# A change to a kernel

A Trainium2 kernel in raw Bass. Each change is traced through the code before it is run; then its result is given, and at the end why.

## The inputs

From the reference program:

~~~python
kernel_name = 'mk_flamingo_gated_d1_seqx_r4_7100e9'
~~~

The reference program's inputs, by name, type and shape:

~~~text
x: float32 [32, 112, 256]
ctx_1024: float32 [32, 375, 256]
g_xattn: float32 [1]
g_ffn: float32 [1]
L0_xattn_wq: float32 [256, 256]
L0_xattn_bq: float32 [256]
L0_xattn_wk: float32 [256, 256]
L0_xattn_bk: float32 [256]
L0_xattn_wv: float32 [256, 256]
L0_xattn_bv: float32 [256]
L0_xattn_wo: float32 [256, 256]
L0_xattn_bo: float32 [256]
L0_ffn_router_w: float32 [256, 8]
L0_ffn_w1: float32 [256, 1024]
L0_ffn_b1: float32 [1024]
L0_ffn_w2: float32 [1024, 256]
L0_ffn_b2: float32 [256]
~~~

## The kernel

This version passes the check below. Parts that the changes do not touch are left out, as marked.

~~~python
from contextlib import ExitStack
import concourse.bass as bass
from concourse import mybir
F32 = mybir.dt.float32
F32R = mybir.dt.float32r
ALU = mybir.AluOpType
ACT = mybir.ActivationFunctionType
AX = mybir.AxisListType
NB, SQ, D = 32, 112, 256
SK = 375
SKP = SK + 1
NH, DH = 16, 16
NPAIR = NH // 2
FF, NE = 1024, 8
GB = 2
NG = NB // GB
TOK = GB * SQ
DC = D // 128
FC = FF // 128
KC, KN = 3, SK // 3
SCALE = float(DH) ** -0.5
EPS = 1e-5
LAG = 4
LAST_PAIR = NB - GB
RING = 4
VW = DH + 1
HR = 3
W_PART = 512
def stages(text):
    out = []
    for word in text.split():
        word, _, late = word.replace("-", "+-").partition("+")
        name, _, i = word.partition(".")
        out.append((name, int(i or 0), int(late or 0)))
    return out
ORDER = [stages(text) for text in (
    """st.5+1 dh.0+2 s.11+1 n2+1 dn.0+2 st.6+1 wo+1 x2n+2 st.7+1 s.12+1 st.8+1 dh.1+2 st.9+1 dn.1+2 kd.0+1
       x2t s.13+1 st.10+1 s.14+1 kd.1+1 ql+1 k.0 k.1 s.15+1 st.11+1 lo.0 rt pv.0+1 pv.1+1 xn rx rw.0 rw.1
       pv.2+1 mt cl+1 pv.3+1 rw.2 rw.3 s.0 up.0 m s.1 up.1 s.2 up.2 lo.1 s.3 au+1 up.3 s.4 up.4 lo.2 s.5
       kd.0 up.5 s.6 lo.3 lo.4 up.6 s.7 xl n1 ct s.8 up.7 s.9 v.2+1 ct-1 st.0 s.10 st.1 kd.1 s.11 rw.4 v.0
       s.12 lo.5 xt s.13 v.1 cl st.2 s.14 st.3 v.2 lo.6 rw.5 st.4 s.15 ol+1 rw.6 q.0 st.5 s.0-1 st.6 q.1""",
    """mt st.7+1 s.1 st.8+1 s.2 k.0 st.9+1 st.10+1 s.3 k.1 st.11+1 pv.0+1 pv.1+1 pv.2+1 l1-1 pv.3+1 m s.4
       au+1 rw.7+1 s.5 st.0 v.0 n2+1 s.6 st.1 s.7 v.1 st.2 st.3 s.8 s.9 n1 wo+1 st.4 s.10 qs+1 lo.7+1 xb+2""")]
SPECIAL = {k: stages(text) for k, text in (
    (-3, """"""),
    (-2, """zp zq zr ld.3 zi wk ld.2 zh cx wq l1 xn tg ld.1 wv k.0 k.1 xt ct v.0 bo ka.0 ld.0 l1-2 q.0 ld.5 q.1
       xn-2 xt-2 ld.4 ld.6 v.1 w.0 v.2"""),
    (-1, """k.0 l1-3 ct v.0 wl xn-3 lw.0 k.1 q.0-1"""),
    (0, """s.0 s.1 cl+3 q.1 s.2 zy v.1+1 s.3 s.4 s.5 on+1 s.6 v.2+1 s.7 s.8 k.0 s.9 s.10 k.1 s.11 ld.7 qs+2 v.0
       s.12 ct xl s.13 v.1 w.1 s.14 s.15 kd.1+2 ql+1 v.2 cl+2 s.0-1"""),
    (1, """mt zo s.1 s.2 kd.0+2 v.0 zv s.3 s.4 v.1 kd.1+2 ct s.5 xt-1 s.6 st.0 xb+2 on+1 st.1 s.7 cl+2 wr k.0
       st.2 s.8 qs+1 lw.1 s.9 st.3 k.1 st.4 kd.0+1 s.10 q.0-1 cl+1 st.5 s.11 m q.1-1 s.12 st.6 w.2 lw.2 pv.0
       ct-1 s.13 st.7 s.14 st.8 s.15 v.2"""),
    (2, """mt pv.1+1 on+1 s.0 s.1 pv.2+1 s.2 s.3 st.9+1 st.10+1 s.4 s.5 kd.1+2 ql+1 st.11+1 s.6 cl+1 st.0 s.7
       st.1 s.8 st.2 s.9 pv.3+1 w.3 au+1 s.10 s.11 st.3 v.0 s.12 st.4 s.13 v.1 st.5 s.14 st.6 s.15 k.0 w.4
       s.0-1"""),
    (3, """mt kd.1+2 s.1 m+1 st.7+1 k.1+1 lw.3 st.8+1 v.2+1 st.9+1 kd.0+2 s.2 s.3 n1+1 xl+1 pv.0+1 st.10+1
       st.11+1 s.4 pv.1+1 w.5 st.0 st.1 s.5 s.6 pv.2+1 pv.3+1 n2+1 ct au+1 lw.4 st.2 s.7 s.8 k.0 st.3 st.4
       cl+1 on+1 n1 k.1 st.5 w.6 s.9 s.10 st.6 pv.0 qs+1 wo+1 s.11 n2 m lw.5 v.0 wo st.7 s.12 st.8 pv.1 s.13
       st.9 x2n+1 v.1 s.14 kd.0+1 s.15 st.10 kd.1+1 lw.6 v.2 st.11 x2t-1 s.0-1 pv.2 pv.3 w.7"""),
    (4, """mt lo.0 l1 s.1 up.0 s.2 up.1 rt lo.1 lo.2 ql+1 s.3 up.2 au+1 s.4 up.3 lo.3 up.4 s.5 s.6 k.0 lo.4 k.1
       s.7 s.8 lw.7 kd.0+1 n1 up.5 up.6 ct s.9 up.7 kd.1+1 s.10 v.0 st.0 xn s.11 st.1 n2 s.12 v.1 st.2 lo.5
       s.13 rx st.3 s.14 xt xb+3 st.4 xl pv.0 m s.15 st.5 st.6 s.0-1 q.0 q.1 lo.6"""),
    (5, """mt cl+2 st.7+1 s.1 st.8+1 k.0 s.2 rw.0+1 lo.7+1 st.9+1 st.10+1 rw.1+1 l1-1 rw.2+1 rw.3+1 k.1 s.3 ct
       st.11+1 kd.0+1 kd.1+1 cl+1 pv.1+1 pv.2+1 pv.3+1 s.4 au+1 v.2+1 s.5 st.0 st.1 s.6 v.0 m s.7 st.2 s.8
       st.3 rw.4+1 wo+1 st.4 qs+1 n1 rw.5+1 rw.6+1 s.9 xb+2 v.1 rw.7+1 s.10"""),
# ... lines 67 to 76 left out
FIRST, LAST = -3, NB + LAG - 1
BATCH = {"k": 2, "v": 2, "q": GB, "wo": -2, "up": -LAG, "dh": -LAG, "dn": -LAG}
def order_of(k):
    return SPECIAL.get(k, ORDER[k % GB])
# ... lines 81 to 95 left out
BANKS = bank_plan()
class At:
    def __init__(self, it, k):
        self.it, self.k = it, k
        self.j = k % GB
        self.ring = k % RING
        self.par = k % 2
        self.gpar = (k // GB) % 2
        self.gquad = (k // GB) % 4
        self.order = order_of(k)
        self.exists = not isinstance(it, int) or 0 <= k < NB
    def shift(self, d):
        return At(self.it, self.k + d)
    def count(self, per, off=0):
        return self.it * (8 * per) + self.k * per + off
    def group(self, per=1, off=0):
        return self.it * (8 // GB * per) + (self.k // GB) * per + off
def past(value):
    return not isinstance(value, int) or value > 0
def held(engine, passed, *waits):
    for s, v in waits:
        if past(v):
            engine.wait_ge(s, v)
            engine.sem_inc(passed, 1)
def build(nc, x, ctxT, g_xattn, g_ffn, wq, bq, wk, bk, wv, bv, wo, bo, wr, w1, b1, w2, b2, out):
    with ExitStack() as ctx:
        def sb(name, shape, dt=F32):
            return ctx.enter_context(nc.sbuf_tensor(name, shape, dt))
        def ps(name):
            return ctx.enter_context(nc.psum_tensor(name, [128, 512], F32))
        def sem(name):
            return ctx.enter_context(nc.semaphore(name))
        WQ = [sb("WQ_HI", [128, DC, D], F32R), sb("WQ_LO", [128, DC, D], F32R)]
        WK = [sb("WK_HI", [128, DC, D], F32R), sb("WK_LO", [128, DC, D], F32R)]
        WV = [sb("WV_HI", [128, DC, D], F32R), sb("WV_LO", [128, DC, D], F32R)]
        WO = sb("WO", [128, DC, D])
        WR = sb("WR", [128, DC, NE])
# ... lines 133 to 135 left out
        BQ = sb("BQ", [128, DC])
        BK = sb("BK", [128, DC])
        B1 = sb("B1", [128, FC])
        BV = sb("BV", [KN, D])
        BO = sb("BO", [SQ, D])
        B2 = sb("B2", [SQ, D])
        GATE = sb("GATE", [128, 2])
        TG = sb("TG", [128, 2])
        IDENT = sb("IDENT", [128, 128])
        MHALF = sb("MHALF", [SQ, GB])
        X = sb("X", [SQ, 4, GB, D])
        CTRAW = sb("CTRAW", [128, DC, SK])
        CT = [sb("CT_HI", [128, 2, DC, SKP], F32R), sb("CT_LO", [128, 2, DC, SKP], F32R)]
# ... lines 149 to 152 left out
        XN = sb("XN", [SQ, GB, D])
        XT = [sb("XT_HI", [128, DC, TOK], F32R), sb("XT_LO", [128, DC, TOK], F32R)]
        QHI = sb("QHI", [128, DC, TOK], F32R)
        QLO = sb("QLO", [128, DC, TOK], F32R)
        QS = sb("QS", [128, 2, 2, NPAIR, TOK], F32R)
        KHI = sb("KHI", [128, DC, SKP], F32R)
        KLO = sb("KLO", [128, DC, SKP], F32R)
        KS = sb("KS", [128, RING, NPAIR, SKP], F32R)
        VA = sb("VA", [KN, RING, KC, NH, VW])
        NEGM = sb("NEGM", [SQ, 2, NH])
        MHI = sb("MHI", [NH, SQ], F32R)
        MLO = sb("MLO", [NH, SQ], F32R)
        PROBS = sb("PROBS", [128, KC * NH * SQ])
        AU = sb("AU", [128, 4 * SQ])
        RINV = sb("RINV", [SQ, 4, 4])
        AN = sb("AN", [SQ, 4, 4, DH])
        ANT = sb("ANT", [128, DC, SQ])
# ... lines 170 to 174 left out
        HG = sb("HG", [128, HR, TOK])
        HT = [sb("HT_HI", [128, FC, TOK], F32R), sb("HT_LO", [128, FC, TOK], F32R)]
        LG = sb("LG", [SQ, GB, NE])
        SORTED = sb("SORTED", [SQ, GB, NE])
        DIFF = sb("DIFF", [SQ, GB, NE])
        ER = sb("ER", [SQ, GB, NE])
        ZR = sb("ZR", [SQ, 4, GB])
        PR = sb("PR", [SQ, GB, 2])
        WN = sb("WN", [SQ, GB, 2])
        WS = sb("WS", [SQ, GB])
        WT = sb("WT", [SQ, GB])
        QD = nc.dram_tensor("q_parts", (2, 2, 64, DC * TOK), F32, kind="Internal").ap()
        S_BANK = [ps("S0"), ps("S1")]
        T_BANK = [ps("T0"), ps("T1")]
        P_BANK = [ps("P0"), ps("P1")]
        OT = ps("OT")
        TR = ps("TR")
        sp_passed = sem("sp_passed")
# ... lines 193 to 196 left out
        wq_loaded = sem("wq_loaded")
        w_loaded = sem("w_loaded")
# ... lines 199 to 202 left out
        w_split = sem("w_split")
        bias_loaded = sem("bias_loaded")
        proj_loaded = sem("proj_loaded")
        rest_loaded = sem("rest_loaded")
        x_loaded = [sem("x_loaded0"), sem("x_loaded1")]
        ct_loaded = sem("ct_loaded")
        ct_hi_done = sem("ct_hi_done")
        ct_lo_done = sem("ct_lo_done")
        pads_zeroed = sem("pads_zeroed")
        qs_low_zeroed = sem("qs_low_zeroed")
        qs_high_zeroed = sem("qs_high_zeroed")
# ... lines 214 to 217 left out
        ones_done = sem("ones_done")
        tanh_done = sem("tanh_done")
        bo_done = sem("bo_done")
        ident_done = sem("ident_done")
# ... lines 222 to 231 left out
        qhi_done = sem("qhi_done")
        qlo_done = sem("qlo_done")
        qs_loaded = sem("qs_loaded")
# ... lines 235 to 239 left out
        qhi_stored = sem("qhi_stored")
        qlo_stored = sem("qlo_stored")
        v_ready = sem("v_ready")
        v_done = sem("v_done")
# ... lines 244 to 251 left out
        pv_done = sem("pv_done")
# ... lines 253 to 257 left out
        ant_done = sem("ant_done")
        wo_ready = sem("wo_ready")
# ... lines 260 to 289 left out
        QS_LOADS = 3 * 2
        N_PROJ = 1 + 2
        N_REST = 1 + 2 + 1 + 4
        TURNED = TR[:, 0:DC * TOK].rearrange("p (c n) -> p c n", c=DC)
        B2W = XN[:, 0, :]
        PT = PROBS[:, :].rearrange("p (k n) -> p k n", k=KC)
        def raw(first, chunks, width):
            return PROBS[:, first:first + chunks * width].rearrange("p (c n) -> p c n", c=chunks)
        THIRD = NH * SQ
        WK_IN, WV_IN, WQ_IN = raw(0, DC, D), raw(THIRD, DC, D), raw(2 * THIRD, DC, D)
        W_IN = HG[:, :, :].rearrange("p r n -> p (r n)")[:, 0:W_PART]
        def w_part(i):
            if i < 4:
                c, n = i % 2, slice(W_PART * (i // 2), W_PART * (i // 2 + 1))
                return w1[c * 128:(c + 1) * 128, n], W_IN, W1[0][:, c, n], W1[1][:, c, n]
            c = slice(2 * (i - 4), 2 * (i - 3))
            return (w2[c.start * 128:c.stop * 128].rearrange("(c p) n -> p c n", p=128),
                    W_IN.rearrange("p (c n) -> p c n", c=2), W2[0][:, c, :], W2[1][:, c, :])
        def head(h):
            return 2 * NPAIR // DC * (h // 2 % DC) + 2 * (h // 2 // DC) + h % 2
        def move_k(engine, b, high):
            for p in (0, 2, 1, 3):
                slots = KS[32 if high else 0:96 if high else 32, b.ring, DC * p:DC * (p + 1), :]
                part = (KHI if high else KLO)[32 * p:32 * p + 32, :, :].rearrange("p c n -> p (c n)").bitcast(F32)
                if high:
                    part = part.unsqueeze(1).to_broadcast([32, 2, DC * SKP])
                engine.dma_start(slots.rearrange("p c n -> p (c n)").bitcast(F32),
                                 part).then_inc(khi_moved if high else klo_moved, 16)
        SPLIT = {"wk": (WK_IN, WK, wk_loaded, wk_split), "wq": (WQ_IN, WQ, wq_loaded, wq_split),
                 "wv": (WV_IN, WV, wv_loaded, wv_split)}
        LOW_ON_DVE = ("wk", "wq")
        block = ctx.enter_context(nc.Block())
        def run(engine, step):
            for k in range(FIRST, LAST + 1):
                step(At(0, k))
        @block.sync
        def _(sp):
            def load(dst, src, loaded):
                sp.dma_start(dst, src).then_inc(loaded, 16)
            def at(first, n):
                return slice(first, first + n) if isinstance(first, int) else bass.ds(sp.snap(first), n)
            def stack_q(g):
                for hh in range(2):
                    for first, step, part in ((DH * hh, 1, 0), (32 + 2 * DH * hh, 2, 0), (33 + 2 * DH * hh, 2, 1)):
                        sp.dma_start(QS[first:first + step * DH:step, g.gpar, hh, :, :].rearrange(
                                         "r (p c) n -> r p (c n)", c=DC).bitcast(F32),
                                     QD[part, hh].rearrange("(p r) n -> r p n", p=4)).then_inc(qs_loaded, 16)
            def step(now):
                for op, i, late in now.order:
# ... lines 339 to 341 left out
                    if op == "ld":
                        if i == 0:
                            load(X[:, 0, :, :], x[0:GB].rearrange("j q d -> q j d"), x_loaded[0])
                        if i == 1:
                            load(WQ_IN, wq.rearrange("(c p) n -> p c n", p=128), wq_loaded)
# ... lines 347 to 355 left out
                        if i == 6:
                            load(BV[:, :], bv.partition_broadcast(KN), proj_loaded)
# ... lines 358 to 361 left out
                    if op == "lw":
                        src, raw_in, _, _ = w_part(i)
                        if i:
                            sp.wait_ge(w_split, 2 * i)
                        load(raw_in, src, w_loaded)
                    if op == "wl":
# ... lines 368 to 371 left out
                        for i in range(2):
                            for c in range(DC):
                                load(WO[64 * i + 32 * c:64 * i + 32 * c + 32, :, :],
                                     wo[128 * c + 32 * i:128 * c + 32 * i + 96].rearrange("(k r) n -> r k n", r=32)[:, 0:3:2, :],
                                     rest_loaded)
# ... lines 377 to 382 left out
                    if op == "ql" and nxt.exists:
# ... lines 384 to 390 left out
                        stack_q(nxt)
# ... lines 392 to 399 left out
                    if op == "qs" and ng.exists:
                        held(sp, sp_passed, (qs_loaded, ng.group(QS_LOADS * 16)), (qhi_done, ng.group(DC, DC)))
                        for hh in range(2):
                            sp.dma_start(QD[0, hh], QHI[64 * hh:64 * hh + 64, :, :].rearrange(
                                "p c n -> p (c n)").bitcast(F32)).then_inc(qhi_stored, 16)
                        held(sp, sp_passed, (qlo_done, ng.group(DC, DC)))
                        for hh in range(2):
                            sp.dma_start(QD[1, hh], QLO[64 * hh:64 * hh + 64, :, :].rearrange(
                                "p c n -> p (c n)").bitcast(F32)).then_inc(qlo_stored, 16)
# ... lines 409 to 419 left out
        def _(pool):
            latest = [(ident_done, 2)]
            def rstd(mv, ve, res, ve_sem, res_sem, n):
                pool.tensor_scalar(ve[:, :], mv[:, :, 1], EPS, None, ALU.add).then_inc(ve_sem, 1)
                pool.wait_ge(ve_sem, n)
                pool.tensor_tensor(res[:, :], ve[:, :], MHALF[:, :], ALU.pow).then_inc(res_sem, 1)
                latest[0] = (res_sem, n)
            def step(now):
                for op, i, late in now.order:
# ... lines 429 to 452 left out
                    if op == "w":
# ... lines 454 to 457 left out
                    if op == "bo":
                        pool.wait_ge(tanh_done, 1)
                        pool.wait_ge(rest_loaded, 16 * N_REST)
# ... lines 461 to 463 left out
                    if op == "ct" and b.shift(3).exists:
# ... lines 465 to 467 left out
                        pool.tensor_copy(CT[0][:, n3.par, :, 0:SK], CTRAW[:, :, :]).then_inc(ct_hi_done, 1)
# ... lines 469 to 472 left out
                    if op == "on":
                        slot = b.k + 1
                        pool.wait_ge(*latest[0])
                        pool.memset(KS[96:98, slot, :, :].bitcast(F32), 1.0).then_inc(ones_done, 1)
                        pool.wait_ge(ones_done, slot + 1)
# ... lines 478 to 511 left out
        def _(act):
            def step(now):
                for stage in now.order:
# ... lines 515 to 527 left out
                    if op == "ka":
                        act.wait_ge(khi_done if i == 0 else klo_done, nn.count(2, 2))
                        move_k(act, nn, i == 0)
                    if op == "cx":
                        act.wait_ge(ct_loaded, 16)
                        act.activation(CT[0][:, 0, :, 0:SK], CTRAW[:, :, :], ACT.Copy).then_inc(ct_hi_done, 1)
                    if op == "tg":
# ... lines 535 to 572 left out
                    if op == "au" and prv.exists:
                        act.wait_ge(pv_done, prv.count(4, 4))
                        if past(prv.count(1)):
                            act.wait_ge(ot_turned, prv.count(1))
                        act.activation(AU[:, :], OT[:, 0:4 * SQ], ACT.Copy).then_inc(au_done, 1)
                    if op == "n2" and pp2.exists:
                        act.wait_ge(an_turned, pp2.count(1, 1))
                        if past(pp2.count(1)):
                            act.wait_ge(wo_ready, pp2.count(1))
                        act.activation(ANT[:, :, :], TR[:, 0:DC * SQ].rearrange("p (c q) -> p c q", c=DC),
                                       ACT.Copy).then_inc(ant_done, 1)
# ... lines 584 to 603 left out
        def _(dve):
            def step(now):
                for stage in now.order:
# ... lines 607 to 616 left out
                    if op == "zo":
# ... lines 618 to 629 left out
                    if op == "wr":
# ... lines 631 to 666 left out
                    if op == "v" and nn.exists:
                        dve.wait_ge(v_ready, nn.count(3, i + 1))
                        if i == 0 and past(nn.count(4, -12)):
                            dve.wait_ge(pv_done, nn.count(4, -12))
                        dve.tensor_tensor(VA[:, nn.ring, i, :, 0:DH],
                                          bank[0:KN, 0:D].rearrange("p (h d) -> p h d", h=NH),
                                          BV[:, :].rearrange("p (h d) -> p h d", h=NH), ALU.add).then_inc(v_done, 1)
# ... lines 674 to 782 left out
        def _(pe):
            last = {0: [], 1: [], "TR": []}
            def take(bank, read_sem, value):
                for s, n in last[bank]:
                    pe.wait_ge(s, n)
                last[bank] = [(read_sem, value)]
            def exact(out, lhs, rhs, chunks=range(DC), first=0, last=DC - 1):
                for c in chunks:
                    for n, (a, w) in enumerate(((0, 0), (0, 1), (1, 0))):
                        mm = pe.matmul(out, lhs(a, c), rhs(w, c), start=(c == first and n == 0),
                                       stop=(c == last and n == 2))
                return mm
            def step(now):
                for stage in now.order:
# ... lines 797 to 801 left out
                    if op == "mt" and prv.exists:
# ... lines 803 to 819 left out
                    if op == "st" and prv.exists:
                        pp, k = i // KC, i % KC
                        if i == 0:
                            if prv.k < RING:
                                pe.wait_ge(ones_done, prv.k + 1)
# ... lines 825 to 834 left out
                    if op == "pv" and prv.exists:
# ... lines 836 to 843 left out
                        for k in range(KC):
                            for j in range(4):
                                h = 4 * i + j
                                mm = pe.matmul(OT[32 * j:32 * j + VW, i * SQ:(i + 1) * SQ],
                                               VA[:, prv.ring, k, head(h), :], PT[0:KN, k, h * SQ:(h + 1) * SQ],
                                               start=(k == 0), stop=(k == KC - 1))
                        mm.then_inc(pv_done, 1)
                    if op == "n1" and pp2.exists:
                        take("TR", an_done, pp2.count(1, 1))
                        pe.wait_ge(au_done, pp2.count(1, 1))
                        for s in range(4):
                            mm = pe.transpose(TR[0:SQ, s * 128:(s + 1) * 128], AU[:, s * SQ:(s + 1) * SQ],
                                              IDENT[:, :])
                        mm.then_inc(ot_turned, 1)
                    if op == "n2" and pp2.exists:
                        take("TR", ant_done, pp2.count(1, 1))
# ... lines 860 to 865 left out
                    if op == "wo" and pp2.exists:
                        take(p, x1_done, pp2.count(1, 1))
                        pe.wait_ge(ant_done, pp2.count(1, 1))
                        if pp2.k == 0:
                            pe.wait_ge(rest_loaded, 16 * N_REST)
                        for c in range(DC):
                            mm = pe.matmul(P_BANK[p][0:SQ, 0:D], ANT[:, c, :], WO[:, c, :],
                                           start=(c == 0), stop=(c == DC - 1))
                        mm.then_inc(wo_ready, 1)
# ... lines 875 to 954 left out
def kernel(**inputs):
# ... lines 956 to 958 left out
    def columns(v):
        return np.ascontiguousarray(np.reshape(v, (-1, 128)).T)
    def heads_apart(w):
        return np.ascontiguousarray(w.reshape(-1, DC, 4, 2, DH).transpose(0, 1, 3, 2, 4).reshape(w.shape))
# ... lines 963 to 984 left out
    aps = {n: nc.dram_tensor(f"in_{n}", v.shape, mybir.dt.from_np(v.dtype), kind="ExternalInput").ap()
           for n, v in laid.items()}
    out = nc.dram_tensor("out_y", (NB, SQ, D), F32, kind="ExternalOutput").ap()
# ... lines 988 to 991 left out
~~~

## The check

Each version is built for the chip and then run in the instruction-level simulator with its race detector on. The run must end, and the outputs must be finite and agree with the reference within bounds. A version can fail by a data race, a semaphore race, a deadlock, NaN or inf, wrong values, a read of memory that it has not written, or a refusal by the build. The simulator fills memory that was never written with NaN and refuses most reads of bytes that still belong to an earlier tile.

## Change 1, to the kernel above

~~~diff
--- before.py
+++ after.py
@@ -23,8 +23,11 @@
 LAG = 4
 LAST_PAIR = NB - GB
 RING = 4
+VRING = 3
 VW = DH + 1
+AUP = 3 * 32 + VW
 HR = 3
+HOT = 6
 W_PART = 512
 def stages(text):
     out = []
@@ -36,34 +39,34 @@
 ORDER = [stages(text) for text in (
     """st.5+1 dh.0+2 s.11+1 n2+1 dn.0+2 st.6+1 wo+1 x2n+2 st.7+1 s.12+1 st.8+1 dh.1+2 st.9+1 dn.1+2 kd.0+1
        x2t s.13+1 st.10+1 s.14+1 kd.1+1 ql+1 k.0 k.1 s.15+1 st.11+1 lo.0 rt pv.0+1 pv.1+1 xn rx rw.0 rw.1
-       pv.2+1 mt cl+1 pv.3+1 rw.2 rw.3 s.0 up.0 m s.1 up.1 s.2 up.2 lo.1 s.3 au+1 up.3 s.4 up.4 lo.2 s.5
-       kd.0 up.5 s.6 lo.3 lo.4 up.6 s.7 xl n1 ct s.8 up.7 s.9 v.2+1 ct-1 st.0 s.10 st.1 kd.1 s.11 rw.4 v.0
-       s.12 lo.5 xt s.13 v.1 cl st.2 s.14 st.3 v.2 lo.6 rw.5 st.4 s.15 ol+1 rw.6 q.0 st.5 s.0-1 st.6 q.1""",
+       pv.2+1 mt cl+1 pv.3+1 rw.2 rw.3 s.0 v.0+1 up.0 m s.1 v.1+1 up.1 s.2 up.2 lo.1 s.3 au+1 up.3 s.4 up.4 lo.2 s.5
+       kd.0 up.5 s.6 lo.3 lo.4 up.6 s.7 xl n1 s.8 up.7 s.9 v.2+1 ct st.0 s.10 st.1 kd.1 s.11 rw.4
+       s.12 lo.5 xt s.13 st.2 s.14 st.3 lo.6 rw.5 st.4 s.15 ol+1 rw.6 q.0 st.5 s.0-1 st.6 q.1""",
     """mt st.7+1 s.1 st.8+1 s.2 k.0 st.9+1 st.10+1 s.3 k.1 st.11+1 pv.0+1 pv.1+1 pv.2+1 l1-1 pv.3+1 m s.4
-       au+1 rw.7+1 s.5 st.0 v.0 n2+1 s.6 st.1 s.7 v.1 st.2 st.3 s.8 s.9 n1 wo+1 st.4 s.10 qs+1 lo.7+1 xb+2""")]
+       au+1 rw.7+1 s.5 st.0 v.0+1 n2+1 s.6 st.1 s.7 v.1+1 v.2+1 ct cl+1 st.2 st.3 s.8 s.9 n1 wo+1 st.4 s.10 qs+1 lo.7+1 xb+2""")]
 SPECIAL = {k: stages(text) for k, text in (
     (-3, """"""),
-    (-2, """zp zq zr ld.3 zi wk ld.2 zh cx wq l1 xn tg ld.1 wv k.0 k.1 xt ct v.0 bo ka.0 ld.0 l1-2 q.0 ld.5 q.1
-       xn-2 xt-2 ld.4 ld.6 v.1 w.0 v.2"""),
-    (-1, """k.0 l1-3 ct v.0 wl xn-3 lw.0 k.1 q.0-1"""),
-    (0, """s.0 s.1 cl+3 q.1 s.2 zy v.1+1 s.3 s.4 s.5 on+1 s.6 v.2+1 s.7 s.8 k.0 s.9 s.10 k.1 s.11 ld.7 qs+2 v.0
-       s.12 ct xl s.13 v.1 w.1 s.14 s.15 kd.1+2 ql+1 v.2 cl+2 s.0-1"""),
-    (1, """mt zo s.1 s.2 kd.0+2 v.0 zv s.3 s.4 v.1 kd.1+2 ct s.5 xt-1 s.6 st.0 xb+2 on+1 st.1 s.7 cl+2 wr k.0
-       st.2 s.8 qs+1 lw.1 s.9 st.3 k.1 st.4 kd.0+1 s.10 q.0-1 cl+1 st.5 s.11 m q.1-1 s.12 st.6 w.2 lw.2 pv.0
-       ct-1 s.13 st.7 s.14 st.8 s.15 v.2"""),
-    (2, """mt pv.1+1 on+1 s.0 s.1 pv.2+1 s.2 s.3 st.9+1 st.10+1 s.4 s.5 kd.1+2 ql+1 st.11+1 s.6 cl+1 st.0 s.7
-       st.1 s.8 st.2 s.9 pv.3+1 w.3 au+1 s.10 s.11 st.3 v.0 s.12 st.4 s.13 v.1 st.5 s.14 st.6 s.15 k.0 w.4
+    (-2, """la.0 la.1 zi zp zq ld.3 ld.2 ld.5 ld.4 hot.0 hot.1 hot.2 hot.3 on wk zh l1 zr cx cl+1 ld.7 wq hot.4 xn k.0
+       k.1 xt wv v.0 ka.0 q.0 q.1 qa qs kd.1 hot.5 cy ct v.1 v.2 ql-1 qb l1-2 xn-2 xt-2 cl xl-2 ld.6 tg"""),
+    (-1, """k.0 l1-3 v.0 xn-3 k.1 kd.0 kd.1 ct v.1 wl lw.0 v.2 q.0-1"""),
+    (0, """s.0 s.1 q.1 s.2 zy s.3 s.4 s.5 s.6 s.7 s.8 k.0 s.9 s.10 k.1 s.11 cl+1 qs v.0
+       s.12 ct lw.1 s.13 v.1 s.14 s.15 v.2 s.0-1"""),
+    (1, """mt zo s.1 s.2  zv ww bv bw bs bo w.0 s.3 s.4  ct s.5 xt-1 s.6 st.0 xb+2 st.1 s.7 wr k.0
+       st.2 s.8 s.9 st.3 k.1 st.4 kd.0+1 kd.1+1 s.10 q.0-1 cl+1 st.5 s.11 m q.1-1 s.12 st.6 pv.0
+       s.13 st.7 s.14 st.8 s.15 """),
+    (2, """mt kd.0+1 kd.1+1 m pv.1+1 s.0 s.1 pv.2+1 s.2 s.3 st.9+1 st.10+1 s.4 s.5 ql+1 st.11+1 s.6 cl+1 st.0 s.7
+       st.1 s.8 st.2 s.9 pv.3+1 v.0+1 v.1+1 v.2+1 au+1 s.10 s.11 st.3  s.12 st.4 s.13  st.5 s.14 st.6 s.15 k.0 lw.2 w.1 ct lw.3 w.2 lw.4 w.3
        s.0-1"""),
-    (3, """mt kd.1+2 s.1 m+1 st.7+1 k.1+1 lw.3 st.8+1 v.2+1 st.9+1 kd.0+2 s.2 s.3 n1+1 xl+1 pv.0+1 st.10+1
-       st.11+1 s.4 pv.1+1 w.5 st.0 st.1 s.5 s.6 pv.2+1 pv.3+1 n2+1 ct au+1 lw.4 st.2 s.7 s.8 k.0 st.3 st.4
-       cl+1 on+1 n1 k.1 st.5 w.6 s.9 s.10 st.6 pv.0 qs+1 wo+1 s.11 n2 m lw.5 v.0 wo st.7 s.12 st.8 pv.1 s.13
-       st.9 x2n+1 v.1 s.14 kd.0+1 s.15 st.10 kd.1+1 lw.6 v.2 st.11 x2t-1 s.0-1 pv.2 pv.3 w.7"""),
-    (4, """mt lo.0 l1 s.1 up.0 s.2 up.1 rt lo.1 lo.2 ql+1 s.3 up.2 au+1 s.4 up.3 lo.3 up.4 s.5 s.6 k.0 lo.4 k.1
-       s.7 s.8 lw.7 kd.0+1 n1 up.5 up.6 ct s.9 up.7 kd.1+1 s.10 v.0 st.0 xn s.11 st.1 n2 s.12 v.1 st.2 lo.5
-       s.13 rx st.3 s.14 xt xb+3 st.4 xl pv.0 m s.15 st.5 st.6 s.0-1 q.0 q.1 lo.6"""),
-    (5, """mt cl+2 st.7+1 s.1 st.8+1 k.0 s.2 rw.0+1 lo.7+1 st.9+1 st.10+1 rw.1+1 l1-1 rw.2+1 rw.3+1 k.1 s.3 ct
-       st.11+1 kd.0+1 kd.1+1 cl+1 pv.1+1 pv.2+1 pv.3+1 s.4 au+1 v.2+1 s.5 st.0 st.1 s.6 v.0 m s.7 st.2 s.8
-       st.3 rw.4+1 wo+1 st.4 qs+1 n1 rw.5+1 rw.6+1 s.9 xb+2 v.1 rw.7+1 s.10"""),
+    (3, """mt m s.1 st.7+1 k.1+1 st.8+1  st.9+1 s.2 s.3 n1+1 xl+1 pv.0+1 st.10+1
+       st.11+1 s.4 pv.1+1 lw.5 w.4 st.0 st.1 s.5 s.6 pv.2+1 pv.3+1 v.0+1 v.1+1 v.2+1 n2+1 ct au+1 lw.6 w.5 st.2 s.7 s.8 k.0 st.3 st.4
+       cl+1 n1 k.1 st.5 lw.7 w.6 s.9 s.10 st.6 pv.0 qs+1 wo+1 s.11 n2 wo st.7 s.12 st.8 pv.1 s.13
+       st.9 x2n+1  s.14 kd.0+1 s.15 st.10 kd.1+1 lw.8 w.7 st.11 x2t-1 ql s.0-1 pv.2 pv.3"""),
+    (4, """mt m v.0+1 v.1+1 v.2+1 lo.0 l1 s.1 up.0 s.2 up.1 rt lo.1 lo.2 s.3 up.2 au+1 s.4 up.3 lo.3 up.4 s.5 s.6 k.0 lo.4 k.1
+       s.7 s.8 kd.0+1 n1 up.5 up.6 ct s.9 up.7 kd.1+1 s.10  st.0 xn s.11 st.1 n2 s.12  st.2 lo.5
+       s.13 rx st.3 s.14 xt xb+3 st.4 xl pv.0 s.15 st.5 st.6 s.0-1 q.0 q.1 lo.6"""),
+    (5, """mt m cl+2 st.7+1 s.1 st.8+1 k.0 s.2 rw.0+1 lo.7+1 st.9+1 st.10+1 rw.1+1 l1-1 rw.2+1 rw.3+1 k.1 s.3 ct
+       st.11+1 kd.0+1 kd.1+1 cl+1 pv.1+1 pv.2+1 pv.3+1 v.0+1 v.1+1 v.2+1 s.4 au+1  s.5 st.0 st.1 s.6  s.7 st.2 s.8
+       st.3 rw.4+1 wo+1 st.4 qs+1 n1 rw.5+1 rw.6+1 s.9 xb+2  rw.7+1 s.10"""),
     (32, """st.5+1 s.11+1 n2+1 pv.0+1 st.6+1 s.12+1 st.7+1 s.13+1 wo+1 s.14+1 st.8+1 st.9+1 s.15+1 x2n+2 dh.0+2
        mt pv.1+1 pv.2+1 x2t st.10+1 st.11+1 dn.0+2 rt st.0 st.1 rx dh.1+2 st.2 rw.0 rw.1 rw.2 rw.3 st.3 au+1
        rw.4 pv.3+1 st.4 st.5 dn.1+2 st.6 rw.5 st.7 pv.0 rw.6 rw.7 lo.0 st.8 st.9 pv.1 st.10 st.11 n1 up.0
@@ -128,7 +131,7 @@
         WQ = [sb("WQ_HI", [128, DC, D], F32R), sb("WQ_LO", [128, DC, D], F32R)]
         WK = [sb("WK_HI", [128, DC, D], F32R), sb("WK_LO", [128, DC, D], F32R)]
         WV = [sb("WV_HI", [128, DC, D], F32R), sb("WV_LO", [128, DC, D], F32R)]
-        WO = sb("WO", [128, DC, D])
+        WO = [sb("WO_HI", [128, DC, D], F32R), sb("WO_LO", [128, DC, D], F32R)]
         WR = sb("WR", [128, DC, NE])
         WR2 = sb("WR2", [128, DC, 2, NE], F32R)
         W1 = [sb("W1_HI", [128, DC, FF], F32R), sb("W1_LO", [128, DC, FF], F32R)]
@@ -136,7 +139,6 @@
         BQ = sb("BQ", [128, DC])
         BK = sb("BK", [128, DC])
         B1 = sb("B1", [128, FC])
-        BV = sb("BV", [KN, D])
         BO = sb("BO", [SQ, D])
         B2 = sb("B2", [SQ, D])
         GATE = sb("GATE", [128, 2])
@@ -158,7 +160,7 @@
         KHI = sb("KHI", [128, DC, SKP], F32R)
         KLO = sb("KLO", [128, DC, SKP], F32R)
         KS = sb("KS", [128, RING, NPAIR, SKP], F32R)
-        VA = sb("VA", [KN, RING, KC, NH, VW])
+        VA = sb("VA", [KN, VRING, KC, NH, VW])
         NEGM = sb("NEGM", [SQ, 2, NH])
         MHI = sb("MHI", [NH, SQ], F32R)
         MLO = sb("MLO", [NH, SQ], F32R)
@@ -166,7 +168,7 @@
         AU = sb("AU", [128, 4 * SQ])
         RINV = sb("RINV", [SQ, 4, 4])
         AN = sb("AN", [SQ, 4, 4, DH])
-        ANT = sb("ANT", [128, DC, SQ])
+        ANT = [sb("ANT_HI", [128, DC, SQ], F32R), sb("ANT_LO", [128, DC, SQ], F32R)]
         X1 = sb("X1", [SQ, 2, GB, D])
         BST2 = sb("BST2", [SQ, GB, 6])
         MV2 = sb("MV2", [SQ, 2, GB, 2])
@@ -216,6 +218,7 @@
         va_ones_done = sem("va_ones_done")
         mhalf_done = sem("mhalf_done")
         ones_done = sem("ones_done")
+        ones_moved = sem("ones_moved")
         tanh_done = sem("tanh_done")
         bo_done = sem("bo_done")
         ident_done = sem("ident_done")
@@ -255,7 +258,15 @@
         rinv_done = sem("rinv_done")
         an_done = sem("an_done")
         an_turned = sem("an_turned")
-        ant_done = sem("ant_done")
+        anthi_done = sem("anthi_done")
+        antlo_done = sem("antlo_done")
+        bv_turned = sem("bv_turned")
+        bvhi_done = sem("bvhi_done")
+        bvlo_done = sem("bvlo_done")
+        bvwo_ready = sem("bvwo_ready")
+        wo_split = sem("wo_split")
+        wo_loaded = sem("wo_loaded")
+        bosum_done = sem("bosum_done")
         wo_ready = sem("wo_ready")
         x1_done = sem("x1_done")
         stats2_done = sem("stats2_done")
@@ -288,8 +299,9 @@
         y_done = sem("y_done")
         out_stored = sem("out_stored")
         QS_LOADS = 3 * 2
-        N_PROJ = 1 + 2
-        N_REST = 1 + 2 + 1 + 4
+        BV = AN[0:1, :, :, :].rearrange("o s j d -> o (s j d)")
+        N_PROJ = 2
+        N_REST = 1 + 2 + 1 + 2
         TURNED = TR[:, 0:DC * TOK].rearrange("p (c n) -> p c n", c=DC)
         B2W = XN[:, 0, :]
         PT = PROBS[:, :].rearrange("p (k n) -> p k n", k=KC)
@@ -298,6 +310,7 @@
         THIRD = NH * SQ
         WK_IN, WV_IN, WQ_IN = raw(0, DC, D), raw(THIRD, DC, D), raw(2 * THIRD, DC, D)
         W_IN = HG[:, :, :].rearrange("p r n -> p (r n)")[:, 0:W_PART]
+        WO_IN = W_IN.rearrange("p (c n) -> p c n", c=DC)
         def w_part(i):
             if i < 4:
                 c, n = i % 2, slice(W_PART * (i // 2), W_PART * (i // 2 + 1))
@@ -315,6 +328,16 @@
                     part = part.unsqueeze(1).to_broadcast([32, 2, DC * SKP])
                 engine.dma_start(slots.rearrange("p c n -> p (c n)").bitcast(F32),
                                  part).then_inc(khi_moved if high else klo_moved, 16)
+        def stack_q(engine, g, halves):
+            for hh in halves:
+                for first, step, part in ((DH * hh, 1, 0), (32 + 2 * DH * hh, 2, 0), (33 + 2 * DH * hh, 2, 1)):
+                    engine.dma_start(QS[first:first + step * DH:step, g.gpar, hh, :, :].rearrange(
+                                         "r (p c) n -> r p (c n)", c=DC).bitcast(F32),
+                                     QD[part, hh].rearrange("(p r) n -> r p n", p=4)).then_inc(qs_loaded, 16)
+        def store_q(engine, src, part, stored):
+            for hh in range(2):
+                engine.dma_start(QD[part, hh], src[64 * hh:64 * hh + 64, :, :].rearrange(
+                    "p c n -> p (c n)").bitcast(F32)).then_inc(stored, 16)
         SPLIT = {"wk": (WK_IN, WK, wk_loaded, wk_split), "wq": (WQ_IN, WQ, wq_loaded, wq_split),
                  "wv": (WV_IN, WV, wv_loaded, wv_split)}
         LOW_ON_DVE = ("wk", "wq")
@@ -328,22 +351,12 @@
                 sp.dma_start(dst, src).then_inc(loaded, 16)
             def at(first, n):
                 return slice(first, first + n) if isinstance(first, int) else bass.ds(sp.snap(first), n)
-            def stack_q(g):
-                for hh in range(2):
-                    for first, step, part in ((DH * hh, 1, 0), (32 + 2 * DH * hh, 2, 0), (33 + 2 * DH * hh, 2, 1)):
-                        sp.dma_start(QS[first:first + step * DH:step, g.gpar, hh, :, :].rearrange(
-                                         "r (p c) n -> r p (c n)", c=DC).bitcast(F32),
-                                     QD[part, hh].rearrange("(p r) n -> r p n", p=4)).then_inc(qs_loaded, 16)
             def step(now):
                 for op, i, late in now.order:
                     b = now.shift(-late)
                     nxt, nn, n4 = b.shift(1), b.shift(2), b.shift(4)
                     prv, ng, pg = b.shift(-1), b.shift(GB), b.shift(-LAG)
                     if op == "ld":
-                        if i == 0:
-                            load(X[:, 0, :, :], x[0:GB].rearrange("j q d -> q j d"), x_loaded[0])
-                        if i == 1:
-                            load(WQ_IN, wq.rearrange("(c p) n -> p c n", p=128), wq_loaded)
                         if i == 2:
                             load(CTRAW[:, :, :], ctxT[0].rearrange("p (c n) -> p c n", c=DC), ct_loaded)
                         if i == 3:
@@ -354,26 +367,34 @@
                         if i == 5:
                             load(WV_IN, wv.rearrange("(c p) n -> p c n", p=128), wv_loaded)
                         if i == 6:
-                            load(BV[:, :], bv.partition_broadcast(KN), proj_loaded)
                             for col, src in enumerate((g_xattn, g_ffn)):
                                 load(GATE[:, col:col + 1], src.partition_broadcast(128), proj_loaded)
                         if i == 7:
                             load(X[:, 1, :, :], x[GB:2 * GB].rearrange("j q d -> q j d"), x_loaded[1])
+                    if op == "on":
+                        sp.wait_ge(ones_done, 1)
+                        sp.dma_start(KS[96:98, :, :, :].rearrange("p r s n -> p (r s) n").bitcast(F32),
+                                     AU[0:2, 0:SKP].unsqueeze(1).to_broadcast([2, RING * NPAIR, SKP])).then_inc(ones_moved, 16)
                     if op == "lw":
-                        src, raw_in, _, _ = w_part(i)
-                        if i:
-                            sp.wait_ge(w_split, 2 * i)
-                        load(raw_in, src, w_loaded)
+                        if i == 0:
+                            for j in range(2):
+                                for c in range(DC):
+                                    load(WO_IN[64 * j + 32 * c:64 * j + 32 * c + 32, :, :],
+                                         wo[128 * c + 32 * j:128 * c + 32 * j + 96].rearrange("(k r) n -> r k n", r=32)[:, 0:3:2, :],
+                                         wo_loaded)
+                        else:
+                            src, raw_in, _, _ = w_part(i - 1)
+                            sp.wait_ge(*((wo_split, 2) if i == 1 else (w_split, 2 * i - 2)))
+                            load(raw_in, src, w_loaded)
                     if op == "wl":
                         load(B1[:, :], b1, rest_loaded)
                         load(BO[:, :], bo.partition_broadcast(SQ), rest_loaded)
                         load(B2[:, :], b2.partition_broadcast(SQ), rest_loaded)
                         load(WR[:, :, :], wr.rearrange("(c p) n -> p c n", p=128), rest_loaded)
-                        for i in range(2):
-                            for c in range(DC):
-                                load(WO[64 * i + 32 * c:64 * i + 32 * c + 32, :, :],
-                                     wo[128 * c + 32 * i:128 * c + 32 * i + 96].rearrange("(k r) n -> r k n", r=32)[:, 0:3:2, :],
-                                     rest_loaded)
+                        for c in range(DC):
+                            load(BV[:, 128 * c:128 * (c + 1)].rearrange("o (i t r) -> o i t r", i=2, t=2),
+                                 bv[64 * c:64 * c + 192].rearrange("(t i r) -> i t r", i=2, r=32)[:, 0:3:2, :].unsqueeze(0),
+                                 rest_loaded)
                     if op == "m" and prv.exists:
                         cols = slice(prv.j * SQ, (prv.j + 1) * SQ)
                         held(sp, sp_passed, (mhi_done, prv.count(1, 1)))
@@ -388,7 +409,7 @@
                             sp.wait_ge(qs_high_zeroed, 1)
                         if nxt.k == GB:
                             sp.wait_ge(qs_next_zeroed, 1)
-                        stack_q(nxt)
+                        stack_q(sp, nxt, range(1 if nxt.k == 0 else 2))
                     if op == "kd" and nn.exists:
                         held(sp, sp_passed, (st_ready, nn.count(12, -36)),
                              (khi_done if i == 0 else klo_done, nn.count(2, 2)))
@@ -398,14 +419,11 @@
                         held(sp, sp_passed, (ct_lo_done, n4.count(1)))
                         sp.dma_start(CTRAW[:, :, :], src).then_inc(ct_loaded, 16)
                     if op == "qs" and ng.exists:
-                        held(sp, sp_passed, (qs_loaded, ng.group(QS_LOADS * 16)), (qhi_done, ng.group(DC, DC)))
-                        for hh in range(2):
-                            sp.dma_start(QD[0, hh], QHI[64 * hh:64 * hh + 64, :, :].rearrange(
-                                "p c n -> p (c n)").bitcast(F32)).then_inc(qhi_stored, 16)
+                        if ng.k:
+                            held(sp, sp_passed, (qs_loaded, ng.group(QS_LOADS * 16)), (qhi_done, ng.group(DC, DC)))
+                            store_q(sp, QHI, 0, qhi_stored)
                         held(sp, sp_passed, (qlo_done, ng.group(DC, DC)))
-                        for hh in range(2):
-                            sp.dma_start(QD[1, hh], QLO[64 * hh:64 * hh + 64, :, :].rearrange(
-                                "p c n -> p (c n)").bitcast(F32)).then_inc(qlo_stored, 16)
+                        store_q(sp, QLO, 1, qlo_stored)
                     if op == "xl" and b.exists and b.shift(2 * GB).exists:
                         src = x[at(b.group(GB, 2 * GB), GB)].rearrange("j q d -> q j d")
                         held(sp, sp_passed, (x1_done, b.group(GB, -GB)), (xn_done, b.group(GB, GB)))
@@ -450,6 +468,11 @@
                         pool.tensor_tensor(parts[1][:, :, :], raw_in, parts[0][:, :, :].bitcast(F32),
                                            ALU.subtract).then_inc(split, 1)
                         latest[0] = (split, 2)
+                    if op == "ww":
+                        pool.wait_ge(wo_split, 1)
+                        pool.tensor_tensor(WO[1][:, :, :], WO_IN, WO[0][:, :, :].bitcast(F32),
+                                           ALU.subtract).then_inc(wo_split, 1)
+                        latest[0] = (wo_split, 2)
                     if op == "w":
                         _, raw_in, high, low = w_part(i)
                         pool.wait_ge(w_split, 2 * i + 1)
@@ -457,7 +480,7 @@
                         latest[0] = (w_split, 2 * i + 2)
                     if op == "bo":
                         pool.wait_ge(tanh_done, 1)
-                        pool.wait_ge(rest_loaded, 16 * N_REST)
+                        pool.wait_ge(bosum_done, 1)
                         pool.tensor_scalar(BO[:, :], BO[:, :], TG[0:SQ, 0:1], None, ALU.mult).then_inc(bo_done, 1)
                         pool.wait_ge(bo_done, 1)
                         latest[0] = (bo_done, 1)
@@ -465,16 +488,12 @@
                         n3 = b.shift(3)
                         last = n3.shift(-2)
                         held(pool, pool_passed, (k_ready, last.count(2, 2)), (v_ready, last.count(3, 3)), (ct_loaded, n3.count(16, 16)))
-                        pool.tensor_copy(CT[0][:, n3.par, :, 0:SK], CTRAW[:, :, :]).then_inc(ct_hi_done, 1)
+                        if n3.k > 1:
+                            pool.tensor_copy(CT[0][:, n3.par, :, 0:SK], CTRAW[:, :, :]).then_inc(ct_hi_done, 1)
                         pool.wait_ge(ct_hi_done, n3.count(1, 1))
                         pool.tensor_tensor(CT[1][:, n3.par, :, 0:SK], CTRAW[:, :, :],
                                            CT[0][:, n3.par, :, 0:SK].bitcast(F32), ALU.subtract).then_inc(ct_lo_done, 1)
                         latest[0] = (ct_lo_done, n3.count(1, 1))
-                    if op == "on":
-                        slot = b.k + 1
-                        pool.wait_ge(*latest[0])
-                        pool.memset(KS[96:98, slot, :, :].bitcast(F32), 1.0).then_inc(ones_done, 1)
-                        pool.wait_ge(ones_done, slot + 1)
                     if op == "lo" and pg.exists and not (pg.k == LAST_PAIR and i % 2):
                         n = pg.group(FC, i // 2 + 1 if pg.k == LAST_PAIR else i + 1)
                         if i == 0 and past(pg.group(GB)):
@@ -525,12 +544,35 @@
                         _, raw_in, high, _ = w_part(i)
                         act.wait_ge(w_loaded, 16 * (i + 1))
                         act.activation(high, raw_in, ACT.Copy).then_inc(w_split, 1)
+                    if op == "qa":
+                        act.wait_ge(qhi_done, DC)
+                        store_q(act, QHI, 0, qhi_stored)
+                    if op == "qb":
+                        act.wait_ge(qhi_stored, 32)
+                        act.wait_ge(qlo_stored, 32)
+                        act.wait_ge(qs_low_zeroed, 1)
+                        act.wait_ge(qs_high_zeroed, 1)
+                        stack_q(act, At(0, 0), range(1, 2))
+                    if op == "la" and i == 0:
+                        act.dma_start(X[:, 0, :, :], x[0:GB].rearrange("j q d -> q j d")).then_inc(x_loaded[0], 16)
+                    if op == "la" and i == 1:
+                        act.dma_start(WQ_IN, wq.rearrange("(c p) n -> p c n", p=128)).then_inc(wq_loaded, 16)
                     if op == "ka":
                         act.wait_ge(khi_done if i == 0 else klo_done, nn.count(2, 2))
                         move_k(act, nn, i == 0)
+                    if op == "ww":
+                        act.wait_ge(wo_loaded, 16 * 2 * DC)
+                        act.activation(WO[0][:, :, :], WO_IN, ACT.Copy).then_inc(wo_split, 1)
+                    if op == "bv":
+                        act.wait_ge(bv_turned, 1)
+                        act.activation(ANT[0][:, :, :], TR[:, 0:DC * SQ].rearrange("p (c q) -> p c q", c=DC),
+                                       ACT.Copy).then_inc(bvhi_done, 1)
                     if op == "cx":
                         act.wait_ge(ct_loaded, 16)
                         act.activation(CT[0][:, 0, :, 0:SK], CTRAW[:, :, :], ACT.Copy).then_inc(ct_hi_done, 1)
+                    if op == "cy":
+                        act.wait_ge(ct_loaded, 32)
+                        act.activation(CT[0][:, 1, :, 0:SK], CTRAW[:, :, :], ACT.Copy).then_inc(ct_hi_done, 1)
                     if op == "tg":
                         act.wait_ge(proj_loaded, 16 * N_PROJ)
                         act.activation(TG[:, :], GATE[:, :], ACT.Tanh).then_inc(tanh_done, 1)
@@ -572,15 +614,19 @@
                                        ACT.Exp, scale=SCALE).then_inc(exp_done, 1)
                     if op == "au" and prv.exists:
                         act.wait_ge(pv_done, prv.count(4, 4))
+                        if prv.k == 0:
+                            act.wait_ge(ones_moved, 16)
                         if past(prv.count(1)):
                             act.wait_ge(ot_turned, prv.count(1))
                         act.activation(AU[:, :], OT[:, 0:4 * SQ], ACT.Copy).then_inc(au_done, 1)
                     if op == "n2" and pp2.exists:
                         act.wait_ge(an_turned, pp2.count(1, 1))
+                        if pp2.k == 0:
+                            act.wait_ge(bvwo_ready, 1)
                         if past(pp2.count(1)):
                             act.wait_ge(wo_ready, pp2.count(1))
-                        act.activation(ANT[:, :, :], TR[:, 0:DC * SQ].rearrange("p (c q) -> p c q", c=DC),
-                                       ACT.Copy).then_inc(ant_done, 1)
+                        act.activation(ANT[0][:, :, :], TR[:, 0:DC * SQ].rearrange("p (c q) -> p c q", c=DC),
+                                       ACT.Copy).then_inc(anthi_done, 1)
                     if op == "x2t" and pg.exists:
                         act.wait_ge(x2t_ready, pg.group(1, 1))
                         act.activation(XT[0][:, :, :], TURNED, ACT.Copy).then_inc(x2thi_done, 1)
@@ -614,6 +660,8 @@
                             dve.memset(part[:, :, :, SK:SKP].bitcast(F32), 0.0).then_inc(pads_zeroed, 1)
                     if op == "zq":
                         dve.memset(QS[:, 0, 1, :, :].bitcast(F32), 0.0).then_inc(qs_high_zeroed, 1)
+                    if op == "on":
+                        dve.memset(AU[0:2, 0:SKP], 1.0).then_inc(ones_done, 1)
                     if op == "zo":
                         dve.memset(OT[:, :], 0.0).then_inc(ot_zeroed, 1)
                     if op in SPLIT and op in LOW_ON_DVE:
@@ -627,6 +675,20 @@
                                           CT[0][:, 0, :, 0:SK].bitcast(F32), ALU.subtract).then_inc(ct_lo_done, 1)
                     if op == "tg":
                         dve.wait_ge(tanh_done, 1)
+                    if op == "bv":
+                        dve.wait_ge(bvhi_done, 1)
+                        dve.tensor_tensor(ANT[1][:, :, :], TR[:, 0:DC * SQ].rearrange("p (c q) -> p c q", c=DC),
+                                          ANT[0][:, :, :].bitcast(F32), ALU.subtract).then_inc(bvlo_done, 1)
+                    if op == "bs":
+                        dve.wait_ge(bvwo_ready, 1)
+                        dve.wait_ge(rest_loaded, 16 * N_REST)
+                        dve.tensor_tensor(BO[:, :], TR[0:SQ, 0:D], BO[:, :], ALU.add).then_inc(bosum_done, 1)
+                    if op == "n2" and pp2.exists:
+                        dve.wait_ge(anthi_done, pp2.count(1, 1))
+                        if past(pp2.count(1)):
+                            dve.wait_ge(wo_ready, pp2.count(1))
+                        dve.tensor_tensor(ANT[1][:, :, :], TR[:, 0:DC * SQ].rearrange("p (c q) -> p c q", c=DC),
+                                          ANT[0][:, :, :].bitcast(F32), ALU.subtract).then_inc(antlo_done, 1)
                     if op == "wr":
                         dve.wait_ge(rest_loaded, 16 * N_REST)
                         dve.tensor_copy(WR2[:, :, 0, :], WR[:, :, :]).then_inc(wr_split, 1)
@@ -666,11 +728,10 @@
                                                  op0=ALU.add, op1=ALU.subtract).then_inc(qlo_done, 1)
                     if op == "v" and nn.exists:
                         dve.wait_ge(v_ready, nn.count(3, i + 1))
-                        if i == 0 and past(nn.count(4, -12)):
-                            dve.wait_ge(pv_done, nn.count(4, -12))
-                        dve.tensor_tensor(VA[:, nn.ring, i, :, 0:DH],
-                                          bank[0:KN, 0:D].rearrange("p (h d) -> p h d", h=NH),
-                                          BV[:, :].rearrange("p (h d) -> p h d", h=NH), ALU.add).then_inc(v_done, 1)
+                        if i == 0 and past(nn.count(4, -8)):
+                            dve.wait_ge(pv_done, nn.count(4, -8))
+                        dve.tensor_copy(VA[:, nn.k % VRING, i, :, 0:DH],
+                                        bank[0:KN, 0:D].rearrange("p (h d) -> p h d", h=NH)).then_inc(v_done, 1)
                     if op == "n1" and pp2.exists:
                         turned = TR[0:SQ, 0:512].rearrange("p (s j e) -> p s j e", s=4, j=4)
                         dve.wait_ge(ot_turned, pp2.count(1, 1))
@@ -799,6 +860,11 @@
                     nn, prv, pp2 = b.shift(2), b.shift(-1), b.shift(-2)
                     ng, pg = b.shift(GB), b.shift(-LAG)
                     p = BANKS.get((now.k, stage), 0)
+                    if op == "hot":
+                        if i == 0:
+                            pe.wait_ge(ident_done, 2)
+                        for n in range(HOT):
+                            pe.transpose(T_BANK[1][:, 0:128], IDENT[:, :], IDENT[:, :])
                     if op == "mt" and prv.exists:
                         take("TR", mlo_done, prv.count(1, 1))
                         pe.wait_ge(max_done, prv.count(16, 16))
@@ -820,8 +886,8 @@
                     if op == "st" and prv.exists:
                         pp, k = i // KC, i % KC
                         if i == 0:
-                            if prv.k < RING:
-                                pe.wait_ge(ones_done, prv.k + 1)
+                            if prv.k == 0:
+                                pe.wait_ge(ones_moved, 16)
                             pe.wait_ge(m_loaded, prv.count(32, 32))
                         if past(prv.count(12, i - 1)):
                             pe.wait_ge(exp_done, prv.count(12, i - 1))
@@ -845,33 +911,43 @@
                             for j in range(4):
                                 h = 4 * i + j
                                 mm = pe.matmul(OT[32 * j:32 * j + VW, i * SQ:(i + 1) * SQ],
-                                               VA[:, prv.ring, k, head(h), :], PT[0:KN, k, h * SQ:(h + 1) * SQ],
+                                               VA[:, prv.k % VRING, k, head(h), :], PT[0:KN, k, h * SQ:(h + 1) * SQ],
                                                start=(k == 0), stop=(k == KC - 1))
                         mm.then_inc(pv_done, 1)
                     if op == "n1" and pp2.exists:
                         take("TR", an_done, pp2.count(1, 1))
                         pe.wait_ge(au_done, pp2.count(1, 1))
                         for s in range(4):
-                            mm = pe.transpose(TR[0:SQ, s * 128:(s + 1) * 128], AU[:, s * SQ:(s + 1) * SQ],
-                                              IDENT[:, :])
+                            mm = pe.transpose(TR[0:SQ, s * 128:s * 128 + AUP], AU[0:AUP, s * SQ:(s + 1) * SQ],
+                                              IDENT[0:AUP, 0:AUP])
                         mm.then_inc(ot_turned, 1)
                     if op == "n2" and pp2.exists:
-                        take("TR", ant_done, pp2.count(1, 1))
+                        take("TR", antlo_done, pp2.count(1, 1))
                         pe.wait_ge(an_done, pp2.count(1, 1))
                         for c in range(DC):
                             mm = pe.transpose(TR[:, c * SQ:(c + 1) * SQ],
                                               AN[:, 2 * c:2 * c + 2, :, :].rearrange("p s j d -> p (s j d)"),
                                               IDENT[0:SQ, 0:SQ])
                         mm.then_inc(an_turned, 1)
+                    if op == "bv":
+                        take("TR", bvlo_done, 1)
+                        pe.wait_ge(rest_loaded, 16 * N_REST)
+                        pe.wait_ge(ones_done, 1)
+                        for c in range(DC):
+                            mm = pe.matmul(TR[:, c * SQ:(c + 1) * SQ], BV[:, 128 * c:128 * (c + 1)], AU[0:1, 0:SQ],
+                                           start=True, stop=True)
+                        mm.then_inc(bv_turned, 1)
+                    if op == "bw":
+                        take("TR", bosum_done, 1)
+                        pe.wait_ge(wo_split, 2)
+                        pe.wait_ge(bvlo_done, 1)
+                        exact(TR[0:SQ, 0:D], lambda part, c: ANT[part][:, c, :],
+                              lambda part, c: WO[part][:, c, :]).then_inc(bvwo_ready, 1)
                     if op == "wo" and pp2.exists:
                         take(p, x1_done, pp2.count(1, 1))
-                        pe.wait_ge(ant_done, pp2.count(1, 1))
-                        if pp2.k == 0:
-                            pe.wait_ge(rest_loaded, 16 * N_REST)
-                        for c in range(DC):
-                            mm = pe.matmul(P_BANK[p][0:SQ, 0:D], ANT[:, c, :], WO[:, c, :],
-                                           start=(c == 0), stop=(c == DC - 1))
-                        mm.then_inc(wo_ready, 1)
+                        pe.wait_ge(antlo_done, pp2.count(1, 1))
+                        exact(P_BANK[p][0:SQ, 0:D], lambda part, c: ANT[part][:, c, :],
+                              lambda part, c: WO[part][:, c, :]).then_inc(wo_ready, 1)
                     if op == "k" and nn.exists:
                         take(p, klo_done, nn.count(2, i + 1))
                         if nn.k == 0:
~~~

### Trace

1. The diff in order:
 - Constants VRING=3, AUP=113 and HOT=6.
 - ORDER and SPECIAL are rescheduled: `v`, `ct`, `cl`, `kd`, `ql`, `m`, `lw`, `w`. New stages are `la`, `hot`, `qa`, `qb`, `cy`, `ww`, `bv`, `bw`, `bs`; `on` moves.
 - WO and ANT become F32R hi/lo pairs. BV moves into AN row 0. VA has three slots.
 - New semaphores: ones_moved, anthi/antlo_done, bv*, wo_split, wo_loaded, bosum_done.
 - N_PROJ=2 and N_REST=6. WO is staged through W_IN (HG).
 - `stack_q` and `store_q` are shared by SP and ACT.
 - Ones are made in AU and moved by DMA to KS[96:98].
 - The V bias is folded into BO. The `n1` transposes narrow to 113 rows.

2. VA ring. Slot `nn.k % VRING` was last read by batch nn.k-3, whose final pv_done is 4(nn.k-3)+4 = 4·nn.k-8, exactly `nn.count(4, -8)`. `v` runs for nn=0,1,2 at k=-2,-1,0, for none at k=1, and for nn=3,4,5,6 at k=2..5. From k=6 both orders use `+1`, so nn=k+1, ending at nn=31 when k=30. Does the wait ever look forward? At k=2, nn=3 needs pv 0: pv.0 at k=1 and pv.1+1..pv.3+1 precede it. At k=4, nn=5 needs pv of 2, finished at the end of k=3. ORDER places pv.3+1 before v.0+1 in both. `pv` reads `prv.k % VRING`. Slots and order agree.

3. CT and CTRAW. `cl` gives n4=1,2 at k=-2, 3 at 0, 4 at 1, 5 at 2, 6 at 3, 7 and 8 at 5, 9 at 6, 10 at 7: each batch once. `ct` gives n3=k+3 once per trip. At n3=1 ACT's `cy` writes hi after ct_loaded 32, bringing ct_hi_done to 2; Pool waits for 2 and raises ct_lo_done to 2; `cl` n4=2 waits for that 2. DVE's `cx` supplied ct_lo_done 1 before CTRAW was reloaded. In odd ORDER trips `ct` precedes `cl+1`, so Pool waits on SP; SP's wait is only for the previous `ct`. At k=5 `ct` n3=8 waits for v of 6, later in the trip, but nothing printed makes that v wait on this Pool position. No cycle.

4. Weight staging. `lw.0` loads WO by four DMAs: wo_loaded 64 = 16·2·DC. ACT writes hi (wo_split 1), Pool lo (2). `lw.1` waits for 2, so W_IN is consumed. Then `lw.i` loads part i-1 after w_split 2i-2, and `w.i` waits w_loaded 16(i+1), reached by `lw.(i+1)`. SP blocks at `lw.1` (k=0) until `ww` (k=1). Does ACT or Pool need SP in between? `cl+1` and `qs` are before `lw.1`; keys 0 and 1 are moved by k=-1. Pool's ct at k=0 needs ct_loaded 64, from that `cl+1`. At k=3, `lw.7` stands between k.0 (nn=5) and kd.0 (nn=4), which the KHI rewrite must wait for; it needs w_split 12, from w.5, before k.0. Closed.

5. Folded bias. Old WO row 64i+32t+r of chunk c is wo row 128t+64c+32i+r. The BV load reads bv[64c + 128t + 32i + r] into 128c+64i+32t+r, the same permutation. `head(h)` with h=8c+4i+2t+r//16 gives 8t+4c+2i+r//16, agreeing. Normalised probabilities sum to one, so bv@WO added to bo before the tanh gate is equivalent. rest_loaded is B1, BO, B2, WR plus two = 96, as N_REST says; proj_loaded is two gates = 32.

6. Bias chain in TR. PE `bv` (K=1, two 112-column outputs) waits rest_loaded and ones_done; `take("TR", …)` waits the preceding reader. ACT copies hi after bv_turned; DVE subtracts after bvhi_done, so the two engines do not meet in the bank. `bw` waits bvlo_done and wo_split 2; `bs` reads after bvwo_ready; later users of TR wait bosum_done through `take`. The two `start=True` matmuls share the bank, but the Trainium skill says first_mm clears bits and not data, so chunk 0's finished values remain.

7. AN row 0 as BV: is it overwritten too early? DVE itself waited bvhi_done, which follows bv_turned, before its first `n1` write. ANT's first true write waits `bvwo_ready`. AU's ones are read by the SP DMA and PE `bv`; `au` waits ones_moved 16 and pv_done 4, the latter after `bv` in PE order, and the skill has matmuls completing in program order.

8. KS ones. The DMA writes partitions 96 and 97 over all 32 slots; `move_k` writes only 0:96. Could a zeroing of KS collide? No KS zeroing is printed; some memset lines are left out. `st` waits ones_moved 16 at prv 0, covering all four ring slots. The source AU[0:2, 0:376] is within 448 columns, written by DVE before ones_done.

9. Queries of group 0. `qa` stores QHI after qhi_done 2 and SP stores QLO. ACT's half 1 waits both stores at 32 and both zeroings; SP takes half 0. Six DMAs give 96 between two queues. A consumer waiting for 96 is sound; the `s` wait is left out. SP's group-1 store waits 96 itself, so later increments are ordered.

10. Attention output. DVE lo waits anthi_done, PE `n2` takes antlo_done, and `wo` waits antlo_done; WO was covered by `bw` on the same engine. Rewrites wait wo_ready. The dropped rest_loaded wait is not needed there. `n1` writes columns to s·128+112; the last useful column is 96+16=112, so 113 suffice, though DVE's exact slice is left out.

11. `hot` writes T_BANK[1] after ident_done 2; later writes there come from the same PE queue and overwrite. `xl-2` waits xn_done 2 and targets X slot 2, unused so far. Space: WO +2048, ANT +896, VA -3264, BV -1024, a net fall of 1344 bytes.

12. bank_plan, the `s` waits and the memset extents are left out. No printed line shows a fault. The riskiest new access is BV in AN row 0 with ones in AU, closed by `bv_turned` through `bvhi_done` and by ones_moved plus pv_done. The forecast is a pass, with residual risk in the two-queue qs_loaded count.

Verdict before the run: it passes the check (chance of passing: 77 in 100).

### Result

The version passed the check.

## Why change 1 passed

A near version deadlocked:

~~~text
DeadlockException: Deadlock detected!
simulate(): machine quiescent with 7 timeline(s) still parked — deadlock:
  Core 0: ACT waits for PE, PE waits for SP, SP waits for ACT.
  Core 0: ACT is stuck at I-2804 (EventSemaphore, just before kernel.py:583): mt_ready (Sem156) is 3 and must be >= 4. PE I-8711 (Matmult, kernel.py:871) would add 1, but comes 27 instructions after I-8681, where PE is stuck; 28 more instructions would add to it.
[cut]
~~~

From that version to this one:

~~~diff
--- before.py
+++ after.py
@@ -61,6 +61,6 @@
        st.11+1 s.4 pv.1+1 lw.5 w.4 st.0 st.1 s.5 s.6 pv.2+1 pv.3+1 v.0+1 v.1+1 v.2+1 n2+1 ct au+1 lw.6 w.5 st.2 s.7 s.8 k.0 st.3 st.4
        cl+1 n1 k.1 st.5 lw.7 w.6 s.9 s.10 st.6 pv.0 qs+1 wo+1 s.11 n2 wo st.7 s.12 st.8 pv.1 s.13
-       st.9 x2n+1  s.14 kd.0+1 s.15 st.10 kd.1+1 lw.8 w.7 st.11 x2t-1 s.0-1 pv.2 pv.3"""),
-    (4, """mt m v.0+1 v.1+1 v.2+1 lo.0 l1 s.1 up.0 s.2 up.1 rt lo.1 lo.2 ql+1 s.3 up.2 au+1 s.4 up.3 lo.3 up.4 s.5 s.6 k.0 lo.4 k.1
+       st.9 x2n+1  s.14 kd.0+1 s.15 st.10 kd.1+1 lw.8 w.7 st.11 x2t-1 ql s.0-1 pv.2 pv.3"""),
+    (4, """mt m v.0+1 v.1+1 v.2+1 lo.0 l1 s.1 up.0 s.2 up.1 rt lo.1 lo.2 s.3 up.2 au+1 s.4 up.3 lo.3 up.4 s.5 s.6 k.0 lo.4 k.1
        s.7 s.8 kd.0+1 n1 up.5 up.6 ct s.9 up.7 kd.1+1 s.10  st.0 xn s.11 st.1 n2 s.12  st.2 lo.5
        s.13 rx st.3 s.14 xt xb+3 st.4 xl pv.0 s.15 st.5 st.6 s.0-1 q.0 q.1 lo.6"""),
~~~

At trip 3 the stage `s.0-1` has b = 4, the first batch of group 2, so PE needs the queries that `ql` loads with nxt = 4. The change also moves `m` to the front of trip 4 (`mt m`). With prv = 3, SP waits there for `mhi_done` 4. PE's trip-4 `mt` comes after its trip-3 `s.0-1`.

In the near version `ql+1` sits in trip 4 behind that `m` (b = 3, nxt = 4, the same load). SP waits at `m`, ACT for PE's transpose of batch 3, and PE for queries SP has not issued. The message gives this ring: ACT lacks `mt_ready` 4, PE waits for SP, SP for ACT. The part shown names neither SP's nor PE's semaphore: `mhi_done` is read from the code of `m`, and `qs_loaded` is likely, since the `s` waits are left out but the place of `ql` is all that differs between the two versions.

The passing version puts `ql` in trip 3, after `qs+1` (ng.k = 4) and before the `m` of trip 4. The rule comes from the code: each engine's program runs its stages in order, so SP must issue the load before waiting on something PE does only after consuming it. The kernel before the change had `ql+1` in trip 4 too, but its `m` for batch 3 stood much later, after `pv.0`. Trip 2 is safe because `mt` precedes its `s.0`.

On a chip. No chip run of this version is shown, and a pass in the simulator leaves that open.

The trace in hindsight. The forecast was right, but no step decided this case: step 9 tested the query loads for group 0 only (and one wait of group 1's store), and the order of `ql` against the moved `m` was never traced, although step 1 lists both as rescheduled. Steps 3 and 4 did test SP order for `cl` and `lw`, and their counts hold. Step 9 leaned on the left-out `s` wait, step 8 on left-out memsets, step 10 on a left-out DVE slice, step 11 on an unprinted `xl` destination, step 12 on bank_plan. The result settles the two-queue `qs_loaded` doubt for the simulator.

To carry over. When a change moves a waiting stage earlier in one engine's program, list the loads now behind it and check whether the producer it awaits must first consume one, especially at trips with an early stage such as `s.0-1`.
